# A change to a kernel

A Trainium2 kernel in raw Bass. Each change is traced through the code before it is run; then its result is given, and at the end why.

## The inputs

From the reference program:

~~~python
kernel_name = 'mk_sandwich_d1_jaxref_r8_614a85'
_drawn_inputs = setup_inputs
def setup_inputs(seed: int=0):
    np.random.seed(seed)
    _w = jnp.asarray
    def _L0_attn_setup():
        import jax, jax.numpy as jnp
        import numpy as np
        DIM = 128
        key = jax.random.key(seed)
        kx, kw = jax.random.split(key)
        x = jax.random.normal(kx, (4, 256, DIM), dtype=jnp.float32)
        W_qkv = jax.random.normal(kw, (3 * DIM, DIM), dtype=jnp.float32) * DIM ** (-0.5)
        return {'x': x, 'W_qkv': W_qkv}
    _L0_attn_in = _L0_attn_setup()
    def _L0_ffn_setup():
        import jax, jax.numpy as jnp
        import numpy as np
        D_IN, D_HID = (128, 512)
        def _ternary(key, shape):
            return jax.random.randint(key, shape, -1, 2).astype(jnp.float32)
        def _tlin(x, w, s):
            return jnp.einsum('bsi,oi->bso', x, w) * s
        key = jax.random.key(seed)
        ks = jax.random.split(key, 12)
        inv = lambda fan: 1.0 / np.sqrt(fan).astype(np.float32)
        return {'x': jax.random.normal(ks[0], (4, 256, D_IN), dtype=jnp.float32), 'w1_w': _ternary(ks[1], (D_HID, D_IN)), 'w1_s': jax.random.uniform(ks[2], (D_HID,), dtype=jnp.float32) * inv(D_IN), 'w2_w': _ternary(ks[3], (D_HID, D_IN)), 'w2_s': jax.random.uniform(ks[4], (D_HID,), dtype=jnp.float32) * inv(D_IN), 'h1_w': _ternary(ks[5], (D_HID, D_HID)), 'h1_s': jax.random.uniform(ks[6], (D_HID,), dtype=jnp.float32) * inv(D_HID), 'h2_w': _ternary(ks[7], (D_HID, D_HID)), 'h2_s': jax.random.uniform(ks[8], (D_HID,), dtype=jnp.float32) * inv(D_HID), 'w3_w': _ternary(ks[9], (D_IN, D_HID)), 'w3_s': jax.random.uniform(ks[10], (D_IN,), dtype=jnp.float32) * inv(D_HID)}
    _L0_ffn_in = _L0_ffn_setup()
    _d = {'L0_attn_x': _L0_attn_in['x'], 'L0_attn_W_qkv': _L0_attn_in['W_qkv'], 'L0_ffn_w1_w': _L0_ffn_in['w1_w'], 'L0_ffn_w1_s': _L0_ffn_in['w1_s'], 'L0_ffn_w2_w': _L0_ffn_in['w2_w'], 'L0_ffn_w2_s': _L0_ffn_in['w2_s'], 'L0_ffn_h1_w': _L0_ffn_in['h1_w'], 'L0_ffn_h1_s': _L0_ffn_in['h1_s'], 'L0_ffn_h2_w': _L0_ffn_in['h2_w'], 'L0_ffn_h2_s': _L0_ffn_in['h2_s'], 'L0_ffn_w3_w': _L0_ffn_in['w3_w'], 'L0_ffn_w3_s': _L0_ffn_in['w3_s']}
    _x0 = _d['L0_attn_x']
    _d['L0_attn_x'] = jax.random.normal(jax.random.fold_in(jax.random.key(seed), 1), (8, 256, 128), dtype=_x0.dtype)
    del _x0
    return _d
def setup_inputs(seed=0):
    import zlib
    import numpy as np
    out = dict(_drawn_inputs(seed))
    spreads = {}
    factors = {}
    for name, (base, spread) in spreads.items():
        noise = np.random.default_rng([zlib.crc32(name.encode()), seed]).standard_normal(out[name].shape)
        drawn = base * np.exp(spread * noise) if base else spread * noise
        out[name] = jnp.asarray(drawn.astype(out[name].dtype))
    for name, factor in factors.items():
        out[name] = (out[name] * factor).astype(out[name].dtype)
    return out
~~~

## The kernel

This version passes the check below. Parts that the changes do not touch are left out, as marked.

~~~python
from contextlib import ExitStack
import numpy as np
import concourse.bass as bass
from concourse import mybir
P = 128
BATCHES, SEQ, D = 8, 256, 128
HID = 512
TILES = BATCHES * SEQ // P
KT = HID // P
EPS = 1e-5
SCALE = float(D) ** -0.5
SIZES = (2, 4, 4, 4, 2)
BLOCKS = len(SIZES)
LAST = BLOCKS - 1
TB = max(SIZES)
TOK = TB * P
T0 = [sum(SIZES[:b]) for b in range(BLOCKS + 1)]
G0 = [t // 2 for t in T0]
def width(b):
    return SIZES[b] * P
def tiles(b):
    return slice(T0[b], T0[b + 1])
def batches(b):
    return range(SIZES[b] // 2)
S_W1, S_W2, S_H1, S_H2, S_W3 = 0, KT, 2 * KT, 3 * KT, 4 * KT
N_SCALES = 4 * KT + 1
def sandwich_kernel(nc, x, w_attn, w12, h1, h2, w3, scales, out):
    f32, f32r = mybir.dt.float32, mybir.dt.float32r
    ACT, ALU = mybir.ActivationFunctionType, mybir.AluOpType
    AX = mybir.AxisListType.X
# ... lines 31 to 33 left out
    with ctx:
        def sb(name, shape, dt=f32):
            return ctx.enter_context(nc.sbuf_tensor(name, shape, dt))
        def bank(name):
            return ctx.enter_context(nc.psum_tensor(name, [P, 512], f32))
        def sem(name):
            return ctx.enter_context(nc.semaphore(name))
# ... lines 41 to 60 left out
        LOW_PARTS = ((0, 3), (3, 6))
# ... lines 62 to 79 left out
        act_full = sb("act_full", [P, KT, TOK])
        a_hi = [sb(f"a{n}_hi", [P, KT, TOK], f32r) for n in (1, 2, 3)]
        a_lo = [sb(f"a{n}_lo", [P, KT, TOK], f32r) for n in (1, 2, 3)]
        yT = sb("yT", [P, TOK])
        F = [bank(f"F{i}") for i in range(4)]
        A = [bank(f"A{i}") for i in range(4)]
        class Lane:
            pass
        def attention_buffers(n):
            b = Lane()
            b.xn, b.probs = sb(f"xn_{n}", [P, TB, D]), sb(f"probs_{n}", [P, TB, SEQ])
            b.xT, b.gT, b.v = sb(f"xT_{n}", [P, TOK]), sb(f"gT_{n}", [P, TOK]), sb(f"v_{n}", [P, TOK])
            b.pT = sb(f"pT_{n}", [P, 2, TOK])
            return b
        half = TOK // 2
        borrowed, odd, even = Lane(), attention_buffers("odd"), attention_buffers("even")
        borrowed.xn = act_full[:, 1, 0:half].rearrange("p (t d) -> p t d", d=D)
        borrowed.probs = act_full[:, 2, :].rearrange("p (t m) -> p t m", m=SEQ)
        borrowed.xT, borrowed.gT = act_full[:, 0, 0:half], act_full[:, 0, half:TOK]
        borrowed.v, borrowed.pT = act_full[:, 1, half:TOK], act_full[:, 3:4, :]
        def up_banks(b, o):
            if b < LAST:
                return F[2 * (o % 2)], F[2 * (o % 2) + 1]
            return ((A[0], A[1]), (A[3], A[2]))[o % 2]
        def gated(b):
            return act_full if b < LAST else odd.pT[:, :, :].rearrange("p g (h t) -> p (g h) t", h=2)
        def full_of(n, b):
            return gated(b) if n == 0 else act_full
        class Banks:
            def __init__(self, xT, gT, v, scores, pT, o, x2T):
                self.xT, self.gT, self.v, self.scores, self.pT, self.o, self.x2T = xT, gT, v, scores, pT, o, x2T
        first_banks = Banks(F[0], F[1], F[2], (F[3],), (F[0],), F[1], F[3])
        third_banks = Banks(F[2], F[2], A[2], (A[2], A[2]), (A[3], A[1]), A[0], A[3])
        other_banks = Banks(A[1], A[1], A[2], (A[3], A[0]), (A[3], A[1]), A[0], A[3])
        def lane(b):
            return borrowed if b == 0 else (even, odd)[b % 2]
        def banks(b):
            return {0: first_banks, 2: third_banks}.get(b, other_banks)
        x_loaded = [sem(f"x_loaded{b}") for b in range(BLOCKS)]
        wa_loaded, w12_loaded, sc_loaded = sem("wa_loaded"), sem("w12_loaded"), sem("sc_loaded")
        h1_loaded, h2_loaded, w3_loaded = sem("h1_loaded"), sem("h2_loaded"), sem("w3_loaded")
        w12_rounded, h1_rounded, h2_rounded, w3_rounded = (
            sem("w12_rounded"), sem("h1_rounded"), sem("h2_rounded"), sem("w3_rounded"))
        warm_ready = sem("warm_ready")
        zeroed, ident_ready = sem("zeroed"), sem("ident_ready")
        qk_summed, qk_ready = sem("qk_summed"), sem("qk_ready")
        w3_diag_ready, w3_row_in_psum, w3_row_ready, w3_scaled_ready = (
            sem("w3_diag_ready"), sem("w3_row_in_psum"), sem("w3_row_ready"), sem("w3_scaled_ready"))
        low_by_act, low_by_dve, flags_in_psum, flags_ready = (
            sem("low_by_act"), sem("low_by_dve"), sem("flags_in_psum"), sem("flags_ready"))
        chain = sem("vector_chain")
        x1_shifted, y_centred = sem("x1_shifted"), sem("y_centred")
        var_ready = [sem(f"var_ready{i}") for i in range(4)]
        rstd_ready = [sem(f"rstd_ready{i}") for i in range(4)]
        xn_ready, xT_in_psum, gT_in_psum, v_in_psum = sem("xn_ready"), sem("xT_in_psum"), sem("gT_in_psum"), sem("v_in_psum")
        xT_by_act, gT_by_act, v_by_act, pT_by_act = sem("xT_by_act"), sem("gT_by_act"), sem("v_by_act"), sem("pT_by_act")
        xT_by_dve, gT_by_dve, v_by_dve, pT_by_dve = sem("xT_by_dve"), sem("gT_by_dve"), sem("v_by_dve"), sem("pT_by_dve")
        scores_ready, max_ready, probs_ready, sums_ready = sem("scores_ready"), sem("max_ready"), sem("probs_ready"), sem("sums_ready")
        pT_in_psum = sem("pT_in_psum")
        o_in_psum, x1_ready, xn2_ready = sem("o_in_psum"), sem("x1_ready"), sem("xn2_ready")
        x2T_in_psum, x2T_hi_ready, x2T_ready = sem("x2T_in_psum"), sem("x2T_hi_ready"), sem("x2T_ready")
        up_in_psum, silu_ready = sem("up_in_psum"), sem("silu_ready")
        h1_in_psum, h2_in_psum, yT_in_psum = sem("h1_in_psum"), sem("h2_in_psum"), sem("yT_in_psum")
        a_full = [sem(f"a{n}_full") for n in (1, 2, 3)]
        a_hi_ready = [sem(f"a{n}_hi_ready") for n in (1, 2, 3)]
        a_lo_pool = [sem(f"a{n}_lo_pool") for n in (1, 2, 3)]
        a_lo_dve = [sem(f"a{n}_lo_dve") for n in (1, 2, 3)]
        yT_ready, y_in_psum = sem("yT_ready"), sem("y_in_psum")
        y_shift_ready, yn_ready, out_ready, last_ready, out_stored = (
            sem("y_shift_ready"), sem("yn_ready"), sem("out_ready"), sem("last_ready"), sem("out_stored"))
        POOL_LO = ((0, 0, 0, 0, 0), (0, 0, 0, 0, 0), (0, 0, 0, 0, 0))
        A1, A2, A3 = range(3)
        def lo_done(n, b, o):
            on_pool = POOL_LO[n]
            if o < on_pool[b]:
                return a_lo_pool[n], sum(on_pool[:b]) + o + 1
            return a_lo_dve[n], KT * b - sum(on_pool[:b]) + o - on_pool[b] + 1
        LOW_ON_DVE = (0, 0, 1, 1, 1, 1)
        def low_half(n):
            if n < 1:
                raw, loaded = w12_raw[:, :], w12_loaded
            elif n < 3:
                raw, loaded = h1_raw[:, 2 * n - 2:2 * n, :].rearrange("p k o -> p (k o)"), h1_loaded
            elif n < 5:
                raw, loaded = h2_raw[:, 2 * n - 6:2 * n - 4, :].rearrange("p k o -> p (k o)"), h2_loaded
            else:
                raw, loaded = w3_raw[:, :], w3_loaded
            return raw.bitcast(mybir.dt.uint16).rearrange("p (n h) -> p n h", h=2)[:, :, 0], loaded
        XT, GT, V, PT = range(4)
        BY_DVE = ((0, 0, 0, 1, 1), (0, 0, 0, 1, 1), (0, 0, 0, 1, 1), (1, 1, 0, 1, 1, 1, 0, 1))
        BY = ((xT_by_act, xT_by_dve), (gT_by_act, gT_by_dve), (v_by_act, v_by_dve), (pT_by_act, pT_by_dve))
        def copied(kind, n):
            e = BY_DVE[kind][n]
            return BY[kind][e], sum(other == e for other in BY_DVE[kind][0:n + 1])
        def wait_copied(engine, kind, n):
            engine.wait_ge(*copied(kind, n))
        def xT_free(engine, b):
            if b > 2:
                engine.wait_ge(scores_ready, G0[b - 1])
                engine.wait_ge(v_in_psum, b - 1)
        def gT_free(engine, b):
            if b > 2:
                engine.wait_ge(scores_ready, G0[b - 1])
        def attended(engine, b):
            if b > 2:
                engine.wait_ge(o_in_psum, G0[b - 1])
        def last_bank(t):
            return (A[2], A[1], A[3], A[0])[t]
        def a_used(n, b):
            return ((h1_in_psum, KT * b), (h2_in_psum, KT * b), (yT_in_psum, b))[n]
        block = ctx.enter_context(nc.Block())
        @block.sync
        def _(sp):
            def load_x(b):
                sp.dma_start(xs[:, tiles(b), :].rearrange("p (g j) d -> p g (j d)", j=2),
                             x_view[:, G0[b]:G0[b + 1], :]).then_inc(x_loaded[b], 16)
            def store(b):
                sp.wait_ge(out_ready, b + 1)
                sp.dma_start(out_view[:, G0[b]:G0[b + 1], :],
                             outs[:, tiles(b), :].rearrange("p (g j) d -> p g (j d)", j=2)).then_inc(out_stored, 16)
            def store_last(t):
                g, j = G0[LAST] + t // 2, t % 2
                sp.wait_ge(last_ready, t + 1)
                sp.dma_start(out_view[:, g, j * D:(j + 1) * D], outs[:, T0[LAST] + t, :]).then_inc(out_stored, 16)
            load_x(0)
            sp.dma_start(wa_raw[:, :], w_attn).then_inc(wa_loaded, 16)
            load_x(1)
            sp.dma_start(sc[:, :], scales).then_inc(sc_loaded, 16)
            load_x(2)
            sp.dma_start(w12_raw[:, :], w12).then_inc(w12_loaded, 16)
            sp.dma_start(h1_raw[:, :, :], h1.rearrange("(k p) o -> p k o", p=P)).then_inc(h1_loaded, 16)
            sp.dma_start(h2_raw[:, :, :], h2.rearrange("(k p) o -> p k o", p=P)).then_inc(h2_loaded, 16)
            load_x(3)
            sp.dma_start(w3_raw[:, :], w3).then_inc(w3_loaded, 16)
            load_x(4)
            store(0)
            store(1)
            store(2)
            store(3)
            store_last(0)
            store_last(1)
            sp.wait_ge(out_stored, 16 * (LAST + SIZES[LAST]))
        @block.gpsimd
        def _(pool):
            nc.gpsimd.memset(warm[:, :], 0.0).then_inc(warm_ready, 1)
            nc.gpsimd.memset(ident[:, :], 0.0).then_inc(zeroed, 1)
            nc.gpsimd.memset(minus_half[:, :], -0.5).then_inc(zeroed, 1)
            nc.gpsimd.memset(ones[:, :], 1.0).then_inc(zeroed, 1)
            nc.gpsimd.memset(ones_sq[:, :], 1.0).then_inc(zeroed, 1)
            pool.wait_ge(zeroed, 4)
            nc.gpsimd.affine_select(out=ident[:, :], in_=ident[:, :], compare_op=ALU.not_equal, fill=1.0, base=0,
                                    pattern=[[-1, P]], channel_multiplier=1).then_inc(ident_ready, 1)
            def round_w12():
                nc.gpsimd.dma_start(w12_hi[:, :], w12).then_inc(w12_rounded, 16)
            def round_h1():
                nc.gpsimd.dma_start(h1_hi[:, :, :], h1.rearrange("(k p) o -> p k o", p=P)).then_inc(h1_rounded, 16)
            def round_h2():
                nc.gpsimd.dma_start(h2_hi[:, :, :], h2.rearrange("(k p) o -> p k o", p=P)).then_inc(h2_rounded, 16)
            def round_w3():
                nc.gpsimd.dma_start(w3_hi[:, :], w3).then_inc(w3_rounded, 16)
            def rsqrt(ln, b):
                pool.wait_ge(var_ready[ln], b + 1)
                nc.gpsimd.tensor_tensor(rstd[:, ln, tiles(b)], ve[:, ln, tiles(b)], minus_half[:, 0:SIZES[b]],
                                        ALU.pow).then_inc(rstd_ready[ln], 1)
            def rsqrt_last(t):
                n = T0[LAST] + t
                pool.wait_ge(var_ready[LN_Y], LAST + t + 1)
                nc.gpsimd.tensor_tensor(rstd[:, LN_Y, n:n + 1], ve[:, LN_Y, n:n + 1], minus_half[:, 0:1],
                                        ALU.pow).then_inc(rstd_ready[LN_Y], 1)
            def lo_part(n, b, o):
                c = slice(0, width(b))
                pool.wait_ge(a_hi_ready[n], KT * b + o + 1)
                pool.wait_ge(a_full[n], KT * b + o + 1)
                nc.gpsimd.tensor_tensor(a_lo[n][:, o, c], full_of(n, b)[:, o, c], a_hi[n][:, o, c].bitcast(f32),
                                        ALU.subtract).then_inc(a_lo_pool[n], 1)
            def last_add(b):
                pool.wait_ge(yn_ready, T0[b + 1])
                pool.wait_ge(x1_ready, b + 1)
                nc.gpsimd.tensor_tensor(outs[:, tiles(b), :], y_n[:, 0:SIZES[b], :], x1[:, tiles(b), :], ALU.add).then_inc(out_ready, 1)
            rsqrt(LN_X, 0)
            rsqrt(LN_X, 1)
            round_w12()
            rsqrt(LN_X, 2)
            round_h1()
            rsqrt(LN_O, 0)
            round_h2()
            rsqrt(LN_X1, 0)
            rsqrt(LN_O, 1)
            rsqrt(LN_X1, 1)
            round_w3()
            rsqrt(LN_X, 3)
            rsqrt(LN_O, 2)
            rsqrt(LN_Y, 0)
            rsqrt(LN_X1, 2)
            rsqrt(LN_X, 4)
            rsqrt(LN_O, 3)
            rsqrt(LN_Y, 1)
            last_add(0)
            rsqrt(LN_X1, 3)
            last_add(1)
            rsqrt(LN_O, 4)
            rsqrt(LN_Y, 2)
            rsqrt(LN_X1, 4)
            last_add(2)
            rsqrt(LN_Y, 3)
            last_add(3)
            rsqrt_last(0)
            rsqrt_last(1)
        @block.scalar
        def _(act):
            def hi_from_psum(dst, src, ready, n, done):
                act.wait_ge(ready, n)
                nc.scalar.activation(dst, src, ACT.Copy).then_inc(done, 1)
            def exps(b, g):
                act.wait_ge(max_ready, G0[b] + g + 1)
                if b > 2:
                    act.wait_ge(pT_in_psum, G0[b - 1])
                for j in range(2):
                    t = T0[b] + 2 * g + j
                    nc.scalar.activation(lane(b).probs[:, 2 * g + j, :], banks(b).scores[g][:, j * SEQ:(j + 1) * SEQ], ACT.Exp,
                                         bias=neg_max[:, t:t + 1], accum_out=sums[:, t:t + 1]).then_inc(probs_ready, 1)
            def xT_copy(b):
                c = slice(0, width(b))
                xT_free(act, b)
                hi_from_psum(lane(b).xT[:, c], banks(b).xT[:, c], xT_in_psum, b + 1, xT_by_act)
            def gT_copy(b):
                c = slice(0, width(b))
                gT_free(act, b)
                hi_from_psum(lane(b).gT[:, c], banks(b).gT[:, c], gT_in_psum, b + 1, gT_by_act)
            def v_copy(b):
                c = slice(0, width(b))
                attended(act, b)
                hi_from_psum(lane(b).v[:, c], banks(b).v[:, c], v_in_psum, b + 1, v_by_act)
            def pT_copy(b, g):
                attended(act, b)
                hi_from_psum(lane(b).pT[:, g, :], banks(b).pT[g][:, :], pT_in_psum, G0[b] + g + 1, pT_by_act)
            def x2T_high(b):
                c = slice(0, width(b))
                if b > 0:
                    act.wait_ge(up_in_psum, KT * b)
                hi_from_psum(x2T_hi[:, c], banks(b).x2T[:, c], x2T_in_psum, b + 1, x2T_hi_ready)
            def silu(b, o):
                c = slice(0, width(b))
                act.wait_ge(up_in_psum, KT * b + o + 1)
                if KT * b + o >= 2:
                    act.wait_ge(a_full[A1], KT * b + o - 1)
                if b == 0 and o == 0:
                    act.wait_ge(sc_loaded, 16)
                nc.scalar.activation(silu1[:, o % 2, c], up_banks(b, o)[0][:, c], ACT.Silu,
                                     scale=sc[:, S_W1 + o:S_W1 + o + 1]).then_inc(silu_ready, 1)
            def gelu(n, b, o):
                c = slice(0, width(b))
                s = (S_H1, S_H2)[n - 1] + o
                act.wait_ge((h1_in_psum, h2_in_psum)[n - 1], KT * b + o + 1)
                if n == A2 and b == LAST:
                    act.wait_ge(*lo_done(A3, b - 1, o))
                else:
                    act.wait_ge(*lo_done(n - 1, b, o))
                nc.scalar.activation(act_full[:, o, c], F[o][:, c], ACT.Gelu, scale=sc[:, s:s + 1]).then_inc(a_full[n], 1)
            def gelu_high(n, b, o):
                c = slice(0, width(b))
                s = (S_H1, S_H2)[n - 1] + o
                act.wait_ge((h1_in_psum, h2_in_psum)[n - 1], KT * b + o + 1)
                if b > 0:
                    act.wait_ge(*a_used(n, b))
                nc.scalar.activation(a_hi[n][:, o, c], F[o][:, c], ACT.Gelu, scale=sc[:, s:s + 1]).then_inc(a_hi_ready[n], 1)
            def scaled_yT(b):
                c = slice(0, width(b))
                act.wait_ge(yT_in_psum, b + 1)
                if b > 0:
                    act.wait_ge(y_in_psum, b)
                nc.scalar.activation(yT[:, c], A[2][:, c], ACT.Copy, scale=sc[:, S_W3:S_W3 + 1]).then_inc(yT_ready, 1)
            def y_normalised(b):
                act.wait_ge(y_shift_ready, b + 1)
                if b > 0:
                    act.wait_ge(out_ready, b)
                for t in range(SIZES[b]):
                    n = T0[b] + t
                    nc.scalar.activation(y_n[:, t, :], A[2][:, t * D:(t + 1) * D], ACT.Identity,
                                         bias=y_shift[:, n:n + 1], scale=rstd[:, LN_Y, n:n + 1]).then_inc(yn_ready, 1)
            def low_sum(n):
                half_words, loaded = low_half(n)
                act.wait_ge(loaded, 16)
                before = sum(not dve_has for dve_has in LOW_ON_DVE[0:n])
                if before > 0:
                    act.wait_ge(low_by_act, before)
                columns = KT * D if n == 5 else 2 * HID
                nc.scalar.activation(low_bits[:, 0:columns], half_words, ACT.Copy,
                                     accum_out=low_sums[:, n:n + 1]).then_inc(low_by_act, 1)
            def qk_copy():
                act.wait_ge(qk_summed, 1)
                nc.scalar.activation(qk[:, :], F[3][:, 0:D], ACT.Copy, scale=SCALE).then_inc(qk_ready, 1)
# ... lines 372 to 433 left out
            gelu(A3, 1, 3)
            silu(2, 0)
            silu(2, 1)
            exps(3, 0)
            exps(3, 1)
            silu(2, 2)
            pT_copy(3, 1)
            silu(2, 3)
            scaled_yT(1)
            gelu_high(A2, 2, 0)
            gelu_high(A2, 2, 1)
            gelu(A2, 2, 0)
            gelu(A2, 2, 1)
            gelu_high(A2, 2, 2)
            gelu(A2, 2, 2)
            gelu_high(A2, 2, 3)
            gelu(A2, 2, 3)
            y_normalised(1)
            gelu_high(A3, 2, 0)
            gelu_high(A3, 2, 1)
            gelu(A3, 2, 0)
            gelu(A3, 2, 1)
            x2T_high(3)
            gelu_high(A3, 2, 2)
            gelu(A3, 2, 2)
            gelu_high(A3, 2, 3)
            gelu(A3, 2, 3)
            silu(3, 0)
            silu(3, 1)
            exps(4, 0)
            silu(3, 2)
            scaled_yT(2)
            silu(3, 3)
            gelu_high(A2, 3, 0)
            gelu_high(A2, 3, 1)
            gelu(A2, 3, 0)
            gelu(A2, 3, 1)
            gelu_high(A2, 3, 2)
            gelu(A2, 3, 2)
            y_normalised(2)
            gelu_high(A2, 3, 3)
            x2T_high(4)
            gelu(A2, 3, 3)
            silu(4, 0)
            silu(4, 1)
            silu(4, 2)
            silu(4, 3)
            gelu_high(A3, 3, 0)
            gelu(A3, 3, 0)
            gelu_high(A3, 3, 1)
            gelu(A3, 3, 1)
            gelu_high(A3, 3, 2)
            gelu_high(A3, 3, 3)
            gelu(A3, 3, 2)
            gelu(A3, 3, 3)
            gelu_high(A2, 4, 0)
            gelu_high(A2, 4, 1)
            gelu(A2, 4, 0)
            gelu(A2, 4, 1)
            scaled_yT(3)
            gelu_high(A2, 4, 2)
            gelu(A2, 4, 2)
            gelu_high(A2, 4, 3)
            gelu(A2, 4, 3)
            gelu(A3, 4, 0)
            gelu(A3, 4, 1)
            y_normalised(3)
            gelu(A3, 4, 2)
            gelu(A3, 4, 3)
        @block.vector
        def _(dve):
            links = [0]
            def link(ins):
                links[0] += 1
                ins.then_inc(chain, 1)
                dve.wait_ge(chain, links[0])
            def lo_from(dst, full, hi, hi_sem, n, done):
                dve.wait_ge(hi_sem, n)
                nc.vector.tensor_tensor(dst, full, hi.bitcast(f32), ALU.subtract).then_inc(done, 1)
            def statistics(b, ln, tile):
                for t in range(SIZES[b]):
                    last = nc.vector.bn_stats(stats[:, ln, T0[b] + t, :], tile(t))
                link(last)
                for t in range(SIZES[b]):
                    last = nc.vector.bn_aggr(mv[:, ln, T0[b] + t, :], stats[:, ln, T0[b] + t, :])
                link(last)
            def variance(b, ln):
                nc.vector.tensor_scalar(ve[:, ln, tiles(b)], mv[:, ln, tiles(b), 1], EPS, None, ALU.add).then_inc(var_ready[ln], 1)
            def normalise(b, ln, src, dst, done):
                dve.wait_ge(rstd_ready[ln], b + 1)
                for t in range(SIZES[b]):
                    n = T0[b] + t
                    nc.vector.tensor_scalar(dst[:, t, :], src[:, n, :], mv[:, ln, n, 0:1], rstd[:, ln, n:n + 1],
                                            ALU.subtract, ALU.mult).then_inc(done, 1)
            def x_statistics(b):
                dve.wait_ge(x_loaded[b], 16)
                statistics(b, LN_X, lambda t: xs[:, T0[b] + t, :])
                variance(b, LN_X)
            def x_normalised(b):
                if b > 2:
                    dve.wait_ge(xT_in_psum, b - 1)
                normalise(b, LN_X, xs, lane(b).xn, xn_ready)
            def copy_from_psum(dst, src, ready, n, done):
                dve.wait_ge(ready, n)
                nc.vector.tensor_copy(dst, src).then_inc(done, 1)
            def xT_copy(b):
                c = slice(0, width(b))
                xT_free(dve, b)
                copy_from_psum(lane(b).xT[:, c], banks(b).xT[:, c], xT_in_psum, b + 1, xT_by_dve)
            def gT_copy(b):
                c = slice(0, width(b))
                gT_free(dve, b)
                copy_from_psum(lane(b).gT[:, c], banks(b).gT[:, c], gT_in_psum, b + 1, gT_by_dve)
            def v_copy(b):
                c = slice(0, width(b))
                attended(dve, b)
                copy_from_psum(lane(b).v[:, c], banks(b).v[:, c], v_in_psum, b + 1, v_by_dve)
            def pT_copy(b, g):
                attended(dve, b)
                copy_from_psum(lane(b).pT[:, g, :], banks(b).pT[g][:, :], pT_in_psum, G0[b] + g + 1, pT_by_dve)
            def maxima(b, g):
                t = T0[b] + 2 * g
                dve.wait_ge(scores_ready, G0[b] + g + 1)
                nc.vector.tensor_reduce(neg_max[:, t:t + 2], banks(b).scores[g][:, :].rearrange("p (j m) -> p j m", j=2),
                                        AX, ALU.max, negate=True).then_inc(max_ready, 1)
            def squared_sums(b):
                dve.wait_ge(probs_ready, T0[b + 1])
                s = sums[:, tiles(b)]
                nc.vector.scalar_tensor_tensor(eps_s2[:, tiles(b)], s, EPS, s, ALU.mult, ALU.mult).then_inc(sums_ready, 1)
            def attention_out(b):
                dve.wait_ge(o_in_psum, G0[b + 1])
                statistics(b, LN_O, lambda t: banks(b).o[:, t * D:(t + 1) * D])
                dve.wait_ge(sums_ready, b + 1)
                nc.vector.tensor_tensor(ve[:, LN_O, tiles(b)], mv[:, LN_O, tiles(b), 1], eps_s2[:, tiles(b)], ALU.add).then_inc(var_ready[LN_O], 1)
            def x1_block(b):
                dve.wait_ge(rstd_ready[LN_O], b + 1)
                for t in range(SIZES[b]):
                    n = T0[b] + t
                    last = nc.vector.scalar_tensor_tensor(x1[:, n, :], banks(b).o[:, t * D:(t + 1) * D], rstd[:, LN_O, n:n + 1],
                                                          xs[:, n, :], ALU.mult, ALU.add)
                last.then_inc(x1_ready, 1)
                nc.vector.tensor_tensor(o_shift[:, tiles(b)], mv[:, LN_O, tiles(b), 0], rstd[:, LN_O, tiles(b)], ALU.mult)
                dve.wait_ge(x1_ready, b + 1)
                statistics(b, LN_X1, lambda t: x1[:, T0[b] + t, :])
                variance(b, LN_X1)
            def x1_normalised(b):
                if b > 0:
                    dve.wait_ge(x2T_in_psum, b)
                normalise(b, LN_X1, x1, xn2, xn2_ready)
            def x2T_low(b):
                c = slice(0, width(b))
                lo_from(x2T_lo[:, c], banks(b).x2T[:, c], x2T_hi[:, c], x2T_hi_ready, b + 1, x2T_ready)
            def gate(b, o):
                c = slice(0, width(b))
                dve.wait_ge(silu_ready, KT * b + o + 1)
                if b == LAST:
                    attended(dve, LAST + 1)
                elif b > 0:
                    dve.wait_ge(*lo_done(A3, b - 1, o))
                nc.vector.scalar_tensor_tensor(gated(b)[:, o, c], up_banks(b, o)[1][:, c], sc[:, S_W2 + o:S_W2 + o + 1],
                                               silu1[:, o % 2, c], ALU.mult, ALU.mult).then_inc(a_full[A1], 1)
            def high(n, b, o):
                c = slice(0, width(b))
                if b > 0 and o == 0:
                    dve.wait_ge(*a_used(n, b))
                dve.wait_ge(a_full[n], KT * b + o + 1)
                nc.vector.tensor_copy(a_hi[n][:, o, c], full_of(n, b)[:, o, c]).then_inc(a_hi_ready[n], 1)
            def low(n, b, o):
                c = slice(0, width(b))
                dve.wait_ge(a_full[n], KT * b + o + 1)
                lo_from(a_lo[n][:, o, c], full_of(n, b)[:, o, c], a_hi[n][:, o, c], a_hi_ready[n], KT * b + o + 1, a_lo_dve[n])
            def y_statistics(b):
                dve.wait_ge(y_in_psum, b + 1)
                statistics(b, LN_Y, lambda t: A[2][:, t * D:(t + 1) * D])
                variance(b, LN_Y)
            def y_shifts(b):
                dve.wait_ge(rstd_ready[LN_Y], b + 1)
                link(nc.vector.tensor_tensor(y_scaled[:, tiles(b)], mv[:, LN_Y, tiles(b), 0], rstd[:, LN_Y, tiles(b)], ALU.mult))
                nc.vector.scalar_tensor_tensor(y_shift[:, tiles(b)], y_scaled[:, tiles(b)], -1.0, o_shift[:, tiles(b)],
                                               ALU.mult, ALU.subtract).then_inc(y_shift_ready, 1)
            def shift_x1(b):
                for t in range(T0[b], T0[b + 1]):
                    nc.vector.tensor_scalar(x1[:, t, :], x1[:, t, :], o_shift[:, t:t + 1], None, ALU.subtract).then_inc(x1_shifted, 1)
            def w3_scale():
                dve.wait_ge(w3_loaded, 16)
                dve.wait_ge(w3_row_ready, 1)
                nc.vector.tensor_tensor(w3_scaled[:, :].rearrange("p (k d) -> p k d", d=D), w3_raw[:, :].rearrange("p (k d) -> p k d", d=D),
                                        w3_row[:, :].unsqueeze(1).to_broadcast([P, KT, D]), ALU.mult).then_inc(w3_scaled_ready, 1)
            def last_statistics(t):
                n = T0[LAST] + t
                dve.wait_ge(y_in_psum, LAST + t + 1)
                link(nc.vector.bn_stats(stats[:, LN_Y, n, :], last_bank(t)[:, 0:D]))
                link(nc.vector.bn_aggr(mv[:, LN_Y, n, :], stats[:, LN_Y, n, :]))
                nc.vector.tensor_scalar(ve[:, LN_Y, n:n + 1], mv[:, LN_Y, n, 1:2], EPS, None, ALU.add).then_inc(var_ready[LN_Y], 1)
            def last_centred(t):
                n = T0[LAST] + t
                nc.vector.tensor_scalar(outs[:, n, :], last_bank(t)[:, 0:D], mv[:, LN_Y, n, 0:1], None, ALU.subtract).then_inc(y_centred, 1)
            def last_out(t):
                n = T0[LAST] + t
                dve.wait_ge(rstd_ready[LN_Y], LAST + t + 1)
                dve.wait_ge(y_centred, t + 1)
                dve.wait_ge(x1_shifted, t + 1)
                nc.vector.scalar_tensor_tensor(outs[:, n, :], outs[:, n, :], rstd[:, LN_Y, n:n + 1], x1[:, n, :],
                                               ALU.mult, ALU.add).then_inc(last_ready, 1)
            def low_sum(n):
                half_words, loaded = low_half(n)
                dve.wait_ge(loaded, 16)
                before = sum(LOW_ON_DVE[0:n])
                if before > 0:
                    dve.wait_ge(low_by_dve, before)
                pairs = (KT * D if n == 5 else 2 * HID) // 2
                nc.vector.scalar_tensor_tensor(low_pairs[:, 0:pairs], half_words[:, 0:pairs], 0.0, half_words[:, pairs:2 * pairs],
                                               ALU.add, ALU.max, accum_out=low_sums[:, n:n + 1]).then_inc(low_by_dve, 1)
            def copy_flags(group):
                dve.wait_ge(flags_in_psum, group + 1)
                first, end = LOW_PARTS[group]
                nc.vector.tensor_reduce(flags[0:1, group:group + 1], (F[1], A[1])[group][0:1, 0:end - first], AX, ALU.max).then_inc(flags_ready, 1)
            def w3_diagonal():
                dve.wait_ge(sc_loaded, 16)
                dve.wait_ge(ident_ready, 1)
                nc.vector.tensor_scalar(w3_diag[:, :], ident[:, :], sc[:, S_W3:S_W3 + 1], None, ALU.mult).then_inc(w3_diag_ready, 1)
            def w3_row_copy():
                dve.wait_ge(w3_row_in_psum, 1)
                nc.vector.tensor_copy(w3_row[:, :], A[3][:, 0:D]).then_inc(w3_row_ready, 1)
            x_statistics(0)
            x_normalised(0)
# ... lines 660 to 681 left out
            gate(0, 1)
            high(A1, 0, 0)
            high(A1, 0, 1)
            low_sum(5)
            low(A1, 0, 0)
            gate(0, 2)
            low(A1, 0, 1)
            high(A1, 0, 2)
            maxima(2, 0)
            low(A1, 0, 2)
            attention_out(1)
            gate(0, 3)
            copy_flags(1)
            high(A1, 0, 3)
            low(A1, 0, 3)
            x1_block(1)
# ... lines 698 to 710 left out
            gate(1, 1)
            high(A1, 1, 0)
            high(A1, 1, 1)
            low(A3, 0, 2)
            low(A1, 1, 0)
# ... lines 716 to 719 left out
            gate(1, 3)
            high(A1, 1, 2)
            squared_sums(2)
            high(A1, 1, 3)
            low(A1, 1, 2)
            low(A1, 1, 3)
# ... lines 726 to 746 left out
            x_normalised(4)
            high(A1, 2, 0)
            gate(2, 1)
            pT_copy(3, 0)
            low(A1, 2, 0)
            high(A1, 2, 1)
            gate(2, 2)
            high(A1, 2, 2)
            low(A1, 2, 1)
            gate(2, 3)
            low(A1, 2, 2)
            squared_sums(3)
            high(A1, 2, 3)
            attention_out(3)
            low(A1, 2, 3)
# ... lines 762 to 765 left out
            xT_copy(4)
            low(A2, 2, 2)
            low(A2, 2, 3)
            y_shifts(1)
            x1_normalised(3)
            low(A3, 2, 0)
            low(A3, 2, 1)
            x2T_low(3)
            low(A3, 2, 2)
            gT_copy(4)
            v_copy(4)
            low(A3, 2, 3)
            gate(3, 0)
            maxima(4, 0)
            gate(3, 1)
            high(A1, 3, 0)
            high(A1, 3, 1)
            low(A1, 3, 0)
            low(A1, 3, 1)
            pT_copy(4, 0)
            gate(3, 2)
            squared_sums(4)
            high(A1, 3, 2)
            attention_out(4)
            gate(3, 3)
            low(A1, 3, 2)
            high(A1, 3, 3)
            low(A1, 3, 3)
            y_statistics(2)
            x1_block(4)
            y_shifts(2)
            low(A2, 3, 0)
            x1_normalised(4)
            low(A2, 3, 1)
            low(A2, 3, 2)
            x2T_low(4)
            low(A2, 3, 3)
            gate(4, 0)
            gate(4, 1)
            gate(4, 2)
            gate(4, 3)
            high(A1, 4, 0)
            high(A1, 4, 1)
            low(A1, 4, 0)
            high(A1, 4, 2)
            low(A1, 4, 1)
            shift_x1(4)
            low(A3, 3, 0)
            low(A1, 4, 2)
            high(A1, 4, 3)
            low(A1, 4, 3)
            low(A3, 3, 1)
            low(A3, 3, 2)
            low(A3, 3, 3)
            w3_scale()
            low(A2, 4, 0)
            low(A2, 4, 1)
            y_statistics(3)
            low(A2, 4, 2)
            low(A2, 4, 3)
            y_shifts(3)
            last_statistics(0)
            last_statistics(1)
            last_centred(0)
            last_centred(1)
            last_out(0)
            last_out(1)
        @block.tensor
        def _(pe):
            flag = {}
            def sum_flags(group):
                if group == 0:
                    pe.wait_ge(x1_ready, 1)
                else:
                    wait_copied(pe, PT, G0[2] - 1)
                parts = range(*LOW_PARTS[group])
                on_dve = sum(LOW_ON_DVE[0:parts[-1] + 1])
                if on_dve > 0:
                    pe.wait_ge(low_by_dve, on_dve)
                if on_dve < parts[-1] + 1:
                    pe.wait_ge(low_by_act, parts[-1] + 1 - on_dve)
                nc.tensor.matmul((F[1], A[1])[group][0:1, 0:len(parts)], ones[:, :], low_sums[:, parts[0]:parts[-1] + 1],
                                 start=True, stop=True).then_inc(flags_in_psum, 1)
            def read_flag(group):
                pe.wait_ge(flags_ready, group + 1)
                flag[group] = pe.value_load(flags[0:1, group:group + 1].bitcast(mybir.dt.int32))
            def x_transposes(b):
                if b == 2:
                    wait_copied(pe, V, 0)
                elif b > 2:
                    if SIZES[b - 1] == 4:
                        wait_copied(pe, PT, G0[b] - 1)
                    if b == 3:
                        pe.wait_ge(flags_ready, 2)
                    else:
                        wait_copied(pe, GT, b - 1)
                for t in range(SIZES[b]):
                    pe.wait_ge(xn_ready, T0[b] + t + 1)
                    last = nc.tensor.transpose(banks(b).xT[:, t * P:(t + 1) * P], lane(b).xn[:, t, :], ident[:, :])
                last.then_inc(xT_in_psum, 1)
            def g_projection(b):
                c = slice(0, width(b))
                wait_copied(pe, XT, b)
                if b == 0:
                    pe.wait_ge(qk_ready, 1)
                nc.tensor.matmul(banks(b).gT[:, c], qk[:, :], lane(b).xT[:, c], start=True, stop=True).then_inc(gT_in_psum, 1)
            def v_projection(b):
                wait_copied(pe, XT, b)
                if b == 0:
                    pe.wait_ge(wa_loaded, 16)
                if b > 1:
                    wait_copied(pe, V, b - 1)
                if b > 2:
                    pe.wait_ge(yn_ready, T0[b - 2])
                for t in range(SIZES[b]):
                    c = slice(t * P, (t + 1) * P)
                    last = nc.tensor.matmul(banks(b).v[:, c], lane(b).xT[:, c], wv, start=True, stop=True)
                last.then_inc(v_in_psum, 1)
# ... lines 884 to 930 left out
            def x2_transposes(b):
                for t in range(SIZES[b]):
                    pe.wait_ge(xn2_ready, T0[b] + t + 1)
                    last = nc.tensor.transpose(banks(b).x2T[:, t * P:(t + 1) * P], xn2[:, t, :], ident[:, :])
                last.then_inc(x2T_in_psum, 1)
            def slow_branch(n, groups, lo_again):
                with pe.If(flag[n] != 0):
                    for out, terms in groups:
                        for k, (_, w_raw, x_hi, _) in enumerate(terms):
                            nc.tensor.matmul(out, w_raw, x_hi.bitcast(f32), start=(k == 0), stop=False, skip_group_check=True)
                        for k, (w_hi, _, _, x_lo) in enumerate(terms[:lo_again]):
                            nc.tensor.matmul(out, w_hi, x_lo, start=False, stop=False, skip_group_check=True)
            def up(b, o):
# ... lines 944 to 949 left out
                if o >= 2:
                    pe.wait_ge(a_full[A1], KT * b + o - 1)
                elif b == LAST:
                    pe.wait_ge(yn_ready, T0[b - 1])
                elif b > 0:
                    pe.wait_ge(a_full[A3], KT * (b - 1) + 2 * o + 2)
                groups = []
                for m in range(2):
                    c = slice(m * HID + o * P, m * HID + (o + 1) * P)
                    groups.append((up_banks(b, o)[m][:, w], [(w12_hi[:, c], w12_raw[:, c], x2T_hi[:, w], x2T_lo[:, w])]))
                for bank, ((w_hi, _, x_hi, _),) in groups:
                    nc.tensor.matmul(bank, w_hi, x_hi, start=True, stop=False)
                slow_branch(0, groups, 0)
                for bank, ((w_hi, _, _, x_lo),) in groups:
                    last = nc.tensor.matmul(bank, w_hi, x_lo, start=False, stop=True)
                last.then_inc(up_in_psum, 1)
            def groups_of(n, b, slices):
                w = slice(0, width(b))
                if n == A3:
                    return [(A[2][:, w], [(w3_hi[:, k * D:(k + 1) * D], w3_raw[:, k * D:(k + 1) * D], a_hi[A3][:, k, w], a_lo[A3][:, k, w])
                                          for k in range(KT)])]
                w_hi, w_raw = ((h1_hi, h1_raw), (h2_hi, h2_raw))[n]
                groups = []
                for o in slices:
                    c = slice(o * P, (o + 1) * P)
                    groups.append((F[o][:, w], [(w_hi[:, k, c], w_raw[:, k, c], a_hi[n][:, k, w], a_lo[n][:, k, w]) for k in range(KT)]))
                return groups
            def bank_free(n, b, slices):
                if n == A1:
                    for o in slices:
                        if b == LAST:
                            pe.wait_ge(a_full[A3], KT * (b - 1) + o + 1)
                        else:
                            pe.wait_ge(a_full[A1], KT * b + 3 + o // 2)
                elif n == A2:
                    for o in slices:
                        pe.wait_ge(a_full[A2], KT * b + o + 1)
                else:
                    wait_copied(pe, V, min(b + 2, BLOCKS - 1))
                    if b == 0 and SIZES[2] == 4:
                        pe.wait_ge(probs_ready, T0[3])
                    if b > 0:
                        pe.wait_ge(yn_ready, T0[b])
                    if b == LAST - 1:
                        pe.wait_ge(a_full[A1], KT * LAST + KT)
            def high_terms(n, b, groups, ks):
                for k in ks:
                    pe.wait_ge(a_hi_ready[n], KT * b + k + 1)
                    if b == 0 and k == 0:
                        pe.wait_ge((h1_rounded, h2_rounded, w3_rounded)[n], 16)
                    for out, terms in groups:
                        nc.tensor.matmul(out, terms[k][0], terms[k][2], start=(k == 0), stop=False)
            def low_terms(n, b, groups, ks):
                last = []
                for k in ks:
                    pe.wait_ge(*lo_done(n, b, k))
                    last = [nc.tensor.matmul(out, terms[k][0], terms[k][3], start=False, stop=(k == KT - 1)) for out, terms in groups]
                return last
            def begin(n, b, slices, early):
                groups = groups_of(n, b, slices)
                bank_free(n, b, slices)
                high_terms(n, b, groups, range(early))
                low_terms(n, b, groups, range(early))
            def end(n, b, slices, early):
                groups = groups_of(n, b, slices)
                if early == 0:
                    bank_free(n, b, slices)
                high_terms(n, b, groups, range(early, KT))
                slow_branch((0, 1, 1)[n], groups, early)
                for last in low_terms(n, b, groups, range(early, KT)):
                    last.then_inc((h1_in_psum, h2_in_psum, yT_in_psum)[n], 1)
            def last_down(t, k):
                pe.wait_ge(a_full[A3], KT * LAST + k + 1)
                if k == 0 and t == 0:
                    pe.wait_ge(w3_scaled_ready, 1)
                    pe.wait_ge(yn_ready, T0[LAST])
                elif k == 0:
                    wait_copied(pe, GT, LAST)
                    if SIZES[LAST - 1] == 4:
                        wait_copied(pe, PT, G0[LAST] - 1)
                last = nc.tensor.matmul(last_bank(t)[:, 0:D], act_full[:, k, t * P:(t + 1) * P], w3_scaled[:, k * D:(k + 1) * D],
                                        start=(k == 0), stop=(k == KT - 1))
                if k == KT - 1:
                    last.then_inc(y_in_psum, 1)
            def w3_broadcast():
                pe.wait_ge(w3_diag_ready, 1)
                nc.tensor.matmul(A[3][:, 0:D], ones_sq[:, :], w3_diag[:, :], start=True, stop=True).then_inc(w3_row_in_psum, 1)
            def y_transposes(b):
                pe.wait_ge(yT_ready, b + 1)
                for t in range(SIZES[b]):
                    last = nc.tensor.transpose(A[2][:, t * P:(t + 1) * P], yT[:, t * P:(t + 1) * P], ident[:, :])
                last.then_inc(y_in_psum, 1)
            def keep_warm(bank, n):
                for _ in range(n):
                    nc.tensor.matmul(bank[:, 0:256], warm[:, 0:P], warm[:, 0:256], start=True, stop=True)
            def qk_product():
                pe.wait_ge(wa_loaded, 16)
                nc.tensor.matmul(F[3][:, 0:D], wa_raw[:, 0:D], wa_raw[:, D:2 * D], start=True, stop=True).then_inc(qk_summed, 1)
# ... lines 1048 to 1183 left out
def kernel(**inputs):
# ... lines 1185 to 1199 left out
    args = [nc.dram_tensor(name, v.shape, mybir.dt.from_np(v.dtype), kind="ExternalInput").ap() for name, v in arrays.items()]
    out = nc.dram_tensor("out", (BATCHES, SEQ, D), mybir.dt.float32, kind="ExternalOutput").ap()
    sandwich_kernel(nc, *args, out)
    result = run_bass_kernel_spmd(nc, [arrays], core_ids=[0])
    return result.results[0]["out"]
~~~

## The check

Each version is built for the chip and then run in the instruction-level simulator with its race detector on. The run must end, and the outputs must be finite and agree with the reference within bounds. A version can fail by a data race, a semaphore race, a deadlock, NaN or inf, wrong values, a read of memory that it has not written, or a refusal by the build. The simulator fills memory that was never written with NaN and refuses most reads of bytes that still belong to an earlier tile.

## Change 1, to the kernel above

~~~diff
--- before.py
+++ after.py
@@ -478,9 +478,7 @@
             silu(4, 1)
             silu(4, 2)
             silu(4, 3)
-            gelu_high(A3, 3, 0)
             gelu(A3, 3, 0)
-            gelu_high(A3, 3, 1)
             gelu(A3, 3, 1)
             gelu_high(A3, 3, 2)
             gelu_high(A3, 3, 3)
@@ -810,10 +808,12 @@
             high(A1, 4, 2)
             low(A1, 4, 1)
             shift_x1(4)
+            high(A3, 3, 0)
             low(A3, 3, 0)
             low(A1, 4, 2)
             high(A1, 4, 3)
             low(A1, 4, 3)
+            high(A3, 3, 1)
             low(A3, 3, 1)
             low(A3, 3, 2)
             low(A3, 3, 3)
~~~

### Trace

1. Hunk 1 (ACT queue): drops `gelu_high(A3, 3, 0)` and `gelu_high(A3, 3, 1)`. These wrote `a_hi[2][:, 0..1, 0:512]` from F[0], F[1] and incremented `a_hi_ready[2]`. Hunk 2 (DVE queue): adds `high(A3, 3, 0)` before `low(A3, 3, 0)` and `high(A3, 3, 1)` before `low(A3, 3, 1)`. These copy `act_full[:, 0..1, 0:512]` into the same `a_hi[2]` slices and increment the same semaphore. No shapes or space change.

2. Operands. `nc.vector.tensor_copy(a_hi[n][:, o, c], full_of(n, b)[:, o, c])` runs fp32 SBUF to f32r SBUF, the form already used for A1. `full_of(2, 3)` is `act_full`. The writer is `gelu(A3, 3, o)`, and `high` waits `a_full[2] >= 4*3+o+1`, which is 13 and 14. Source data is therefore present.

3. Removed waits. `gelu_high` waited `h2_in_psum >= 13` or `14` and `a_used(2, 3)`, which is `yT_in_psum >= 3`. The following `gelu(A3, 3, o)` repeats the h2 wait itself. The added `high` with o=0 repeats `yT_in_psum >= 3`; o=1 follows it on the DVE queue. The overwrite of block 2's high parts stays guarded.

4. Is `act_full` overwritten before the moved read? The next writer of slice o is `gelu(A2, 4, o)`, which by `if n == A2 and b == LAST` waits `lo_done(A3, 3, o)`, that is `a_lo_dve[2] >= 13+o`. `low(A3, 3, o)` follows `high(A3, 3, o)` in DVE order, so that hazard closes.

5. Could it deadlock? `low(A3, 3, 0)` already stood at this place and already waited `a_full[2] >= 13`, so the new wait at o=0 adds no new dependency for DVE. The same holds for o=1 with 14. PE now gets the high parts of k=0,1 later, but it already needed the low parts from these places. The ACT gelus of block 3 wait on A2 low parts, issued earlier on DVE. No new cycle is visible; the PE call order is left out.

6. Semaphore counts. `a_hi_ready[2]` must go 12 to 16 over block 3. Four increments remain: two from DVE (o=0,1) and two from ACT, `gelu_high(A3, 3, 2)` and `gelu_high(A3, 3, 3)`. The total is right. Does the count still name the slice?

7. ACT order is `gelu(A3,3,0)`, `gelu(A3,3,1)`, `gelu_high(A3,3,2)`, `gelu_high(A3,3,3)`. The waits of `gelu_high(A3,3,2)` are `h2_in_psum >= 15` and `yT_in_psum >= 3`. Neither comes from the DVE copies: h2 of block 3 uses `a_hi[1]` and `a_lo[1]`, and yT count 3 is block 2. Nothing makes ACT wait for `high(A3, 3, 0)`.

8. DVE, meanwhile, must reach `high(A3, 3, 0)` after the four gates of block 4, three `high(A1, 4, ..)`, two lows and `shift_x1(4)`; `high(A3, 3, 1)` comes later still, behind `low(A1, 4, 3)`. From 12, ACT can take the semaphore to 13 and 14 before either copy. The Trainium architecture page says that engines run in parallel and synchronise only through semaphores, so the relative order is free.

9. Who waits? PE `high_terms` does `pe.wait_ge(a_hi_ready[n], KT * b + k + 1)`: at k=0 it wants 13, at k=1 it wants 14. ACT's o=2 and o=3 increments can satisfy the second while slice 1 still holds block 2. The DVE's `low(A3, 3, 0)` also waits 13, and ACT may satisfy it instead of the copy just ahead; the Trainium skill's Vector page warns that a same-engine read after write is not safe without a semaphore. Conversely, k=2 wants 15, which any three increments meet.

10. Does the passing kernel show a closing wait? At block 2, `gelu_high(A3, 2, 0)` waits `yT_in_psum >= 2`, after PE has consumed all of block 1's high parts, so there the increments are separated. Inside block 3 nothing comparable stands between DVE and ACT. Later blocks give no rescue: block 4 uses `last_down` and never touches `a_hi_ready[2]`.

11. Weighing: data lifetimes of `act_full`, operands and deadlock close. The fault is that `a_hi_ready[2]` gets unordered increments from two engines, so waits for 13 to 15 can be met by different ones. This holds by construction on every schedule; a stale read of `a_hi[2][:, 1]` by PE follows as a data race. The semaphore race is forecast as the first report.

Verdict before the run: it fails with a semaphore race (chance of passing: 4 in 100).

### Result

The version failed with a semaphore race.

~~~text
SemaphoreRace: DVE (I-1137) waits for semaphore $172 a3_hi_ready >= 13, which can be met by Activation (I-468) (incremented it to 13) and also by DVE (I-1134) (incremented it to 14): on hardware the wait may pass after either.
~~~

## Trying a fix

Step 9 holds: DVE I-1137 is the wait of `low(A3, 3, 0)` for `a3_hi_ready >= 13`; Activation I-468 is `gelu_high(A3, 3, 2)`, counted as 13, and DVE I-1134 is `high(A3, 3, 0)`, counted as 14. ACT must wait for both copies first.

~~~diff
--- before.py
+++ after.py
@@ -481,4 +481,5 @@
             gelu(A3, 3, 0)
             gelu(A3, 3, 1)
+            act.wait_ge(a_hi_ready[A3], KT * 3 + 2)
             gelu_high(A3, 3, 2)
             gelu_high(A3, 3, 3)
~~~

Counts 13 and 14 now come from DVE in queue order, and ACT's 15 and 16 follow its wait for 14, so each count names its slice. The new risk is a deadlock through ACT. The copies need `gelu(A3, 3, 0)` and `gelu(A3, 3, 1)`, block 4's silus and gates, and `h1_in_psum >= 16`. None of these likely needs ACT work behind the new wait. The PE call order is left out, which leaves some doubt. Chance of passing: 92 in 100.

The patched version passed the check.

The pass confirms that no semaphore race or deadlock remains in the simulator; the patched version was not run on a chip. The patch cures the fault and keeps both copies on DVE. It orders more than the data needs: `gelu_high(A3, 3, 2)` reads nothing that the copies write, yet it now waits behind `high(A3, 3, 1)`. A second semaphore for the DVE copies was another possible mend. The deadlock forecast partly guessed at the left-out PE order.

## Why change 1 failed

An increment that a wait did not count is safe if it is ordered after the wait, or after the increments that the wait counted. The simulator's message applies this rule: a wait that unordered increments can meet in more than one way is a semaphore race.

In the kernel that passed first, ACT's `gelu_high` made all four block-3 increments, in one queue's order.

A chip could compute wrong values. This was not run, and for PE it rests on the left-out call order: `high_terms` at k=1 could pass 14 on ACT's increment and read block 2's `a_hi[2][:, 1]`. DVE's `low` could pass early too.

The trace in hindsight. Steps 6 to 9 decided it, and they hold; step 9 also named the DVE wait that the message reports. The result bears out the ordering doubt of step 8: the check found that ACT's increment could be the one to 13. The stale slice that step 11 expects was not reported, and remains likely rather than shown. Step 5 rested partly on the left-out PE call order. The failing run neither confirms nor refutes its deadlock finding, but the patched version ran to its end with the same DVE order and one more wait on ACT, which supports it.

To carry over. When some producers of a shared counting semaphore move to another engine, check for each wait that the count still identifies the slice; a correct total does not show it. An increment that a wait does not count is safe if it is ordered after that wait, or after the increments that the wait counts.
